# A change to a kernel

A Trainium2 kernel in Tile for eight cores. Each change is traced through the code before it is run; then its result is given, and at the end why.

## The inputs

From the reference program:

~~~python
kernel_name = 'mk_xattn_seq_d1_seqx_r4_473709'
_drawn_inputs = setup_float32
def setup_float32(seed: int=0):
    np.random.seed(seed)
    _w = jnp.asarray
    def _rec_inputs():
        import jax
        import jax.numpy as jnp
        _rk = jax.random.key(0)
        x = -0.000125 + 0.9999 * jax.random.normal(jax.random.fold_in(_rk, 1), (2, 512, 512), jnp.float32)
        _lenS = 512 - jax.random.randint(jax.random.fold_in(_rk, 7), (2,), 0, max(1, 512 // 4) + 1, jnp.int32)
        _lenS2 = 1024 - jax.random.randint(jax.random.fold_in(_rk, 8), (2,), 0, max(1, 1024 // 4) + 1, jnp.int32)
        _ctx_1024P = jax.random.normal(jax.random.fold_in(_rk, 11), (2, 16, 256), jnp.float32)
        _ctx_1024c = jax.random.dirichlet(jax.random.fold_in(_rk, 511), 0.3 * jnp.ones((16,), jnp.float32), (2, 1024))
        _ctx_1024t = jnp.einsum('bsk,bkd->bsd', _ctx_1024c, _ctx_1024P)
        _ctx_1024t = _ctx_1024t * jax.lax.rsqrt(jnp.mean(jnp.square(_ctx_1024t)) + 1e-12) * 0.953939
        ctx_1024 = 4.13588e-05 + 0.999923 * (_ctx_1024t + 0.3 * jax.random.normal(jax.random.fold_in(_rk, 611), (2, 1024, 256), jnp.float32))
        return (x, ctx_1024)
    x, ctx_1024 = _rec_inputs()
    def _L0_xattn_setup():
        import jax, jax.numpy as jnp
        import numpy as np
        EPS = 1e-06
        def _rmsnorm(x, w):
            var = jnp.mean(jnp.square(x), axis=-1, keepdims=True)
            return x * jax.lax.rsqrt(var + EPS) * w
        key = jax.random.key(0)
        ks = jax.random.split(key, 6)
        B, N, M = (4, 1024, 512)
        d_model, memory_dim = (512, 256)
        hidden_states = jax.random.normal(ks[0], (B, N, d_model), dtype=jnp.float32)
        memory = jax.random.normal(ks[1], (B, M, memory_dim), dtype=jnp.float32)
        W_mem = jax.random.normal(ks[2], (d_model, memory_dim), dtype=jnp.float32) / np.sqrt(memory_dim)
        W_gate = jax.random.normal(ks[3], (d_model, 2 * d_model), dtype=jnp.float32) / np.sqrt(2 * d_model)
        b_gate = jax.random.normal(ks[4], (d_model,), dtype=jnp.float32) * 0.01
        norm_w = jnp.ones((d_model,), dtype=jnp.float32)
        return {'hidden_states': hidden_states, 'memory': memory, 'W_mem': W_mem, 'W_gate': W_gate, 'b_gate': b_gate, 'norm_w': norm_w}
    _L0_xattn_all = _L0_xattn_setup()
    _L0_xattn_in = {k: v for k, v in _L0_xattn_all.items() if k in ('W_mem', 'W_gate', 'b_gate', 'norm_w')}
    del _L0_xattn_all
    return {'x': x, 'ctx_1024': ctx_1024, 'L0_xattn_W_mem': _L0_xattn_in['W_mem'], 'L0_xattn_W_gate': _L0_xattn_in['W_gate'], 'L0_xattn_b_gate': _L0_xattn_in['b_gate'], 'L0_xattn_norm_w': _L0_xattn_in['norm_w']}
def setup_float32(seed=0):
    import zlib
    import numpy as np
    out = dict(_drawn_inputs(seed))
    spreads = {'L0_xattn_norm_w': (1.0, 0.2)}
    factors = {'L0_xattn_b_gate': 53.777}
    for name, (base, spread) in spreads.items():
        noise = np.random.default_rng([zlib.crc32(name.encode()), seed]).standard_normal(out[name].shape)
        drawn = base * np.exp(spread * noise) if base else spread * noise
        out[name] = jnp.asarray(drawn.astype(out[name].dtype))
    for name, factor in factors.items():
        out[name] = (out[name] * factor).astype(out[name].dtype)
    return out
def setup_inputs():
    return {k: jnp.asarray(v).astype(jnp.bfloat16) for k, v in setup_float32(0).items()}
~~~

## The kernel

This version passes the check below.

~~~python
import math
import concourse.bass as bass
import concourse.tile as tile
from concourse import mybir
from concourse.kernels.custom_comms.operand import DstId, remote_transfer
from concourse.libnrt import (
    PhysicalAddress,
    get_dma_mask_from_physical,
    logical_to_physical_core_id,
)
BF = mybir.dt.bfloat16
F32 = mybir.dt.float32
ACTF = mybir.ActivationFunctionType
ALU = mybir.AluOpType
AX = mybir.AxisListType.X
ET = mybir.EngineType
P = 128
D = 512
E = 256
M = 1024
EPS = 1e-6
LANES = (7, 8)
FAN = 5
SCALE = 1.0 / (D ** 0.5)
def input_shard_spec():
    return {
        "x": ("core_a", ("core_b", "hbm"), None),
        "ctx_1024": ("core_a", None, None),
        "L0_xattn_W_gate": (("core_b", "hbm"), None),
    }
def phys_of(arm, rank):
    base = arm.logical - arm.logical % 8 - 128 * (arm.logical // 128)
    return logical_to_physical_core_id(base + rank, arm.node_id_4, trn_type="TRN2")
def engines_of(mask):
    return [e for e in range(16) if mask >> e & 1]
def bits(engines):
    return sum(1 << e for e in engines)
def share(tc, cc, sem, src, dst):
    nc = tc.nc
    for arm in tc.SwitchCoreId([ET.Pool]):
        rank = arm.logical % 8
        me = arm.pa.phys
        masks = [get_dma_mask_from_physical(me, phys_of(arm, r)) for r in range(8)]
        taken, transfers = 0, []
        for r in range(rank - rank % 4, rank - rank % 4 + 4):
            if r == rank:
                continue
            use = bits(engines_of(masks[r] & ~taken)[:FAN])
            taken |= use
            pa = PhysicalAddress.from_phys(phys_of(arm, r))
            transfers.append(
                remote_transfer(
                    dst_ids=[DstId(rid=pa.rid, pnc=pa.pnc)], dma_engine_mask=use,
                    remote_sem=sem.sem, src=src, dst=dst[:, rank % 4],
                )
            )
        cc.remote_dma_fused(transfers)
        nc.gpsimd.tensor_copy(dst[:, rank % 4], src)
def kernel(tc, ins, outs):
    nc = tc.nc
    x_d = ins["x"][0]
    ctx_d = ins["ctx_1024"][0]
    wm_d = ins["L0_xattn_W_mem"]
    wg_d = ins["L0_xattn_W_gate"]
    b_d = ins["L0_xattn_b_gate"]
    nw_d = ins["L0_xattn_norm_w"]
    out_d = outs[0]
    with (
        tc.tile_pool(name="sb", bufs=1) as sb,
        tc.tile_pool(name="ps", bufs=1, space=bass.MemoryType.PSUM) as ps,
    ):
        x = sb.tile([P, D], BF, name="x")
        ctx = sb.tile([P, 8, E], BF, name="ctx")
        wm = sb.tile([P, 4, E], BF, name="wm")
        wg = sb.tile([P, 2 * D], BF, name="wg")
        bias = sb.tile([P, D], BF, name="bias")
        nw = sb.tile([P, D], BF, name="nw")
        ident = sb.tile([P, P], BF, name="ident")
        ones = sb.tile([P, P], BF, name="ones")
        junk = sb.tile([P, D], BF, name="junk")
        xT = sb.tile([P, 4, P], BF, name="xT")
        xwT = sb.tile([P, 2, P], BF, name="xwT")
        ctxT = sb.tile([P, 2, M], BF, name="ctxT")
        wms = sb.tile([P, E], BF, name="wms")
        slabw = sb.tile([P, 2, P], BF, name="slabw")
        wallw = sb.tile([P, 4, 2, P], BF, name="wallw")
        slabx = sb.tile([P, 4, P], BF, name="slabx")
        slabm = sb.tile([P, 2, P], BF, name="slabm")
        g2s = sb.tile([P, 4, P], BF, name="g2s")
        wallx = sb.tile([P, 4, 4, P], BF, name="wallx")
        wallm = sb.tile([P, 4, 2, P], BF, name="wallm")
        allf = sb.tile([P, 8, D], BF, name="allf")
        allr = sb.tile([P, 8], F32, name="allr")
        mx = sb.tile([P, 2], F32, name="mx")
        negm = sb.tile([P, 1], F32, name="negm")
        dm = sb.tile([P, 1], F32, name="dm")
        euler = sb.tile([P, 1], F32, name="euler")
        fa = sb.tile([P, 1], F32, name="fa")
        ex = sb.tile([P, M], BF, name="ex")
        expT = sb.tile([P, 8, P], BF, name="expT")
        s2 = sb.tile([P, 3], F32, name="s2")
        s1 = sb.tile([P, 2], F32, name="s1")
        rs = sb.tile([P, 1], BF, name="rs")
        dfa = sb.tile([P, P], BF, name="dfa")
        cas = sb.tile([P, E], BF, name="cas")
        rbs = sb.tile([P, P], F32, name="rbs")
        cT = sb.tile([P, 2, P], BF, name="cT")
        th = sb.tile([P, D], BF, name="th")
        t1 = sb.tile([P, D], BF, name="t1s")
        f = sb.tile([P, D], BF, name="f")
        seen = sb.tile([P, 1], BF, name="seen")
        fw = sb.tile([P, D], BF, name="fw")
        sq = sb.tile([P, D], BF, name="sq")
        ss = sb.tile([P, 1], F32, name="ss")
        v = sb.tile([P, 2], F32, name="v")
        rstd = sb.tile([P, 1], F32, name="rstd")
        o = sb.tile([P, E], BF, name="o")
        on = sb.tile([P, 8, D], BF, name="on")
        collective = tc.collective(
            replica_groups=[list(range(8))], shared_outs=[wallx[:], wallm[:], wallw[:], allf[:], allr[:]],
            sems=7,
        )
        with collective as cc, tc.manual_schedule():
            sem_x, sem_m = cc.sems[0:2]
            sem_w = cc.sems[6]
            sem_f = (cc.sems[2:4], cc.sems[4:6])
            nc.sync.dma_start(out=x[:], in_=x_d[:, :])
            nc.sync.dma_start(out=wg[:, 0:D], in_=wg_d[:, 0:D])
            ctx_r = ctx_d[:, :].rearrange("(p c) e -> p c e", c=8)
            wm_r = wm_d[:, :].rearrange("(c p) e -> p c e", p=P)
            pairs = [slice(2 * q, 2 * q + 2) for q in range(4)]
            nc.sync.dma_start(out=ctx[:, pairs[0], :], in_=ctx_r[:, pairs[0], :])
            nc.sync.dma_start(out=ctx[:, pairs[1], :], in_=ctx_r[:, pairs[1], :])
            nc.sync.dma_start(out=wm[:, pairs[0], :], in_=wm_r[:, pairs[0], :])
            nc.sync.dma_start(out=wm[:, pairs[1], :], in_=wm_r[:, pairs[1], :])
            nc.sync.dma_start(out=ctx[:, pairs[2], :], in_=ctx_r[:, pairs[2], :])
            nc.sync.dma_start(out=ctx[:, pairs[3], :], in_=ctx_r[:, pairs[3], :])
            nc.sync.dma_start(out=wg[:, D : 2 * D], in_=wg_d[:, D : 2 * D])
            for arm in tc.SwitchCoreId([ET.SP]):
                k = arm.logical % 4
                nc.sync.dma_start(out=wms[:], in_=wm_d[k * P : (k + 1) * P, :])
            nc.sync.dma_start(out=nw[:], in_=nw_d[:].unsqueeze(0).to_broadcast([P, D]))
            nc.vector.memset(ones[:], 1.0)
            nc.vector.memset(junk[:], 0.0)
            nc.vector.memset(euler[:], math.e)
            nc.gpsimd.affine_select(
                out=ident[:], in_=ones[:], compare_op=ALU.is_equal, fill=0.0, base=0,
                pattern=[[-1, P]], channel_multiplier=1,
            )
            nc.gpsimd.memset(bias[:], 0.0)
            nc.gpsimd.dma_start(out=bias[0:1, :], in_=b_d[:].unsqueeze(0))
            nc.scalar.preload_act_table(ACTF.Exp)
            warm = ps.tile([P, D], F32, name="warm", tag="g", bufs=1)
            for i in range(13):
                nc.tensor.matmul(
                    warm[:, 0:P], junk[:, 0:P], junk[:, 0:P], start=True, stop=True
                )
            t = ps.tile([P, 4, P], BF, name="t0", tag="tr", bufs=2)
            for c in range(4):
                nc.tensor.transpose(t[:, c, :], x[:, c * P : (c + 1) * P], ident[:])
            nc.vector.tensor_copy(xT[:], t[:])
            def slab_turn(half, dst, tag):
                tw = ps.tile([P, 4, P], BF, name="tw", tag=tag, bufs=2 if tag == "tr" else 1)
                for c in range(4):
                    nc.tensor.transpose(
                        tw[:, c, :], wg[:, (4 * half + c) * P : (4 * half + c + 1) * P], ident[:]
                    )
                nc.scalar.copy(dst, tw[:])
            slab_turn(0, slabx[:], "sl")
            share(tc, cc, sem_x, slabx[:], wallx[:])
            def turn(q):
                tag = ("tr", "tr", "sl", "tr")[q]
                t = ps.tile([P, 2, 2, P], BF, name="t1", tag=tag, bufs=2 if tag == "tr" else 1)
                for eb in range(2):
                    for c in range(2):
                        nc.tensor.transpose(
                            t[:, eb, c, :], ctx[:, q * 2 + c, eb * P : (eb + 1) * P], ident[:]
                        )
                copy = nc.scalar.copy if q == 2 else nc.vector.tensor_copy
                copy(ctxT[:, :, q * E : (q + 1) * E], t[:].rearrange("p b c n -> p b (c n)"))
            turn(0)
            turn(1)
            xw = [
                ps.tile([P, P], F32, name="xw0", tag="misc", bufs=1),
                ps.tile([P, P], F32, name="xw1", tag="mc", bufs=1),
            ]
            for d2 in range(2):
                for eb in range(2):
                    for dc in (2 * d2, 2 * d2 + 1):
                        nc.tensor.matmul(
                            xw[eb][:], wm[:, dc, eb * P : (eb + 1) * P], xT[:, dc, :],
                            start=dc == 0, stop=dc == 3,
                        )
            nc.vector.tensor_scalar_mul(xwT[:, 0, :], xw[0][:], SCALE)
            nc.scalar.mul(xwT[:, 1, :], xw[1][:], SCALE)
            turn(2)
            turn(3)
            sc = [
                ps.tile([P, 512], F32, name="sc0", tag="sc0", bufs=1),
                ps.tile([P, 512], F32, name="sc1", tag="sc1", bufs=1),
            ]
            def scores(h, lo, hi):
                for eb in range(2):
                    nc.tensor.matmul(
                        sc[h][:, lo:hi], xwT[:, eb, :], ctxT[:, eb, h * 512 + lo : h * 512 + hi],
                        start=eb == 0, stop=eb == 1,
                    )
            scores(0, 0, 512)
            nc.vector.tensor_reduce(mx[:, 0:1], sc[0][:], axis=AX, op=ALU.max, negate=True)
            slab_turn(1, g2s[:], "tr")
            scores(1, 0, 256)
            scores(1, 256, 512)
            nc.vector.tensor_reduce(mx[:, 1:2], sc[1][:], axis=AX, op=ALU.max, negate=True)
            nc.vector.tensor_tensor(negm[:], mx[:, 0:1], mx[:, 1:2], op=ALU.min)
            nc.scalar.activation(
                ex[:, 0:512], sc[0][:], ACTF.Exp, bias=mx[:, 0:1], accum_out=s2[:, 0:1]
            )
            nc.gpsimd.tensor_tensor(dm[:], negm[:], mx[:, 0:1], op=ALU.subtract)
            nc.gpsimd.tensor_tensor(fa[:], euler[:], dm[:], op=ALU.pow)
            for k in range(2):
                nc.scalar.activation(
                    ex[:, 512 + k * E : 512 + (k + 1) * E], sc[1][:, k * E : (k + 1) * E],
                    ACTF.Exp, bias=negm[:], accum_out=s2[:, 1 + k : 2 + k],
                )
            g = [
                ps.tile([P, E], F32, name="g0", tag="g", bufs=1),
                ps.tile([P, E], F32, name="g1", tag="misc", bufs=1),
            ]
            for h in range(2):
                nc.tensor.matmul(
                    g[h][:], ones[:], bias[:, h * E : (h + 1) * E], start=True, stop=False
                )
            tm = ps.tile([P, 2, P], BF, name="tm", tag="sl", bufs=1)
            for eb in range(2):
                nc.tensor.transpose(tm[:, eb, :], wms[:, eb * P : (eb + 1) * P], ident[:])
            nc.scalar.mul(slabw[:], tm[:], 0.5)
            mp = ps.tile([P, 2, P], F32, name="mp", tag="mc", bufs=1)
            for eb in range(2):
                for dc in range(4):
                    nc.tensor.matmul(
                        mp[:, eb, :], wm[:, dc, eb * P : (eb + 1) * P], g2s[:, dc, :],
                        start=dc == 0, stop=dc == 3,
                    )
            nc.vector.tensor_copy(slabm[:], mp[:])
            share(tc, cc, sem_m, slabm[:], wallm[:])
            nc.gpsimd.tensor_scalar_mul(dfa[:], ident[:], fa[:])
            share(tc, cc, sem_w, slabw[:], wallw[:])
            cc.wait_inc(sem_x, 3 * FAN, acquire=[wallx[:]])
            def gate_x(h, chunks):
                for k in chunks:
                    nc.tensor.matmul(
                        g[h][:], xT[:, k, :], wallx[:, 2 * h : 2 * h + 2, k, :],
                        start=False, stop=False,
                    )
            gate_x(0, (0, 1))
            def turn_ex(k, tag, copy):
                t = ps.tile([P, 2, P], BF, name="t4", tag=tag, bufs=2 if tag == "tr" else 1)
                for c in range(2):
                    lo = (2 * k + c) * P
                    nc.tensor.transpose(t[:, c, :], ex[:, lo : lo + P], ident[:])
                copy(expT[:, pairs[k], :], t[:])
            turn_ex(0, "tr", nc.vector.tensor_copy)
            turn_ex(1, "tr", nc.vector.tensor_copy)
            gate_x(0, (2, 3))
            gate_x(1, (0, 1))
            ca = ps.tile([P, E], F32, name="ca", tag="sc0", bufs=1)
            def context_a(chunks):
                for c in chunks:
                    nc.tensor.matmul(
                        ca[:], expT[:, c, :], ctx[:, c, :], start=c == 0, stop=c == 3
                    )
            turn_ex(2, "mc", nc.vector.tensor_copy)
            nc.vector.scalar_tensor_tensor(
                s1[:, 0:1], s2[:, 0:1], fa[:], s2[:, 1:2], op0=ALU.mult, op1=ALU.add
            )
            nc.vector.tensor_add(s1[:, 1:2], s1[:, 0:1], s2[:, 2:3])
            context_a((0, 1, 2))
            turn_ex(3, "tr", nc.vector.tensor_copy)
            with nc.allow_low_precision("broadcast through the PE array in bf16"):
                nc.vector.reciprocal(rs[:], s1[:, 1:2])
            context_a((3,))
            for eb in range(2):
                es = slice(eb * P, (eb + 1) * P)
                nc.scalar.copy(cas[:, es], ca[:, es])
            cs = [
                ps.tile([P, P], F32, name="cs0", tag="sc1", bufs=1),
                ps.tile([P, P], F32, name="cs1", tag="tr", bufs=2),
            ]
            def context(eb, chunks):
                for c in chunks:
                    nc.tensor.matmul(
                        cs[eb][:], ctx[:, c, eb * P : (eb + 1) * P], expT[:, c, :],
                        start=c == 4, stop=False,
                    )
            def add_a(eb):
                nc.tensor.matmul(
                    cs[eb][:], cas[:, eb * P : (eb + 1) * P], dfa[:], start=False, stop=True
                )
            context(0, (4,))
            rb = ps.tile([P, P], F32, name="rb", tag="mc", bufs=1)
            nc.tensor.matmul(
                rb[:], rs[:].to_broadcast([P, P]), ident[:], start=True, stop=True
            )
            context(1, (4,))
            nc.vector.tensor_copy(rbs[:], rb[:])
            context(0, (5,))
            context(1, (5,))
            context(0, (6, 7))
            add_a(0)
            nc.vector.tensor_mul(cT[:, 0, :], cs[0][:], rbs[:])
            context(1, (6, 7))
            add_a(1)
            nc.vector.tensor_mul(cT[:, 1, :], cs[1][:], rbs[:])
            gate_x(1, (2, 3))
            cc.wait_inc(sem_m, 3 * FAN, acquire=[wallm[:]])
            mc = [
                ps.tile([P, E], F32, name="mc0", tag="sc0", bufs=1),
                ps.tile([P, E], F32, name="mc1", tag="mc", bufs=1),
            ]
            halves = [slice(0, E), slice(E, D)]
            for h in range(2):
                for eb in range(2):
                    nc.tensor.matmul(
                        g[h][:], cT[:, eb, :], wallm[:, 2 * h : 2 * h + 2, eb, :],
                        start=False, stop=eb == 1,
                    )
                nc.scalar.activation(th[:, halves[h]], g[h][:], ACTF.Tanh, scale=0.5)
            cc.wait_inc(sem_w, 3 * FAN, acquire=[wallw[:]])
            nc.vector.tensor_copy(seen[:], th[:, 0:1])
            for h in range(2):
                for eb in range(2):
                    nc.tensor.matmul(
                        mc[h][:], cT[:, eb, :], wallw[:, 2 * h : 2 * h + 2, eb, :], start=eb == 0, stop=eb == 1
                    )
                nc.vector.scalar_tensor_tensor(
                    t1[:, halves[h]], th[:, halves[h]], 1.0, mc[h][:], op0=ALU.add, op1=ALU.mult
                )
            first, second = halves
            for hs in halves:
                nc.vector.tensor_add(f[:, hs], t1[:, hs], x[:, hs])
            nc.vector.tensor_mul(fw[:, first], f[:, first], nw[:, first])
            nc.scalar.preload_act_table_set("natural_log_exp_and_others")
            nc.scalar.activation(
                sq[:, first], f[:, first], ACTF.Square, scale=D ** -0.5, accum_out=ss[:]
            )
            nc.vector.tensor_tensor_reduce(
                out=sq[:, second], in0=f[:, second], in1=f[:, second],
                scale=1.0 / D, scalar=EPS, op0=ALU.mult, op1=ALU.add, accum_out=v[:, 0:1],
            )
            nc.vector.tensor_mul(fw[:, second], f[:, second], nw[:, second])
            nc.scalar.activation(v[:, 1:2], ss[:], ACTF.Ln, bias=v[:, 0:1])
            nc.scalar.activation(rstd[:], v[:, 1:2], ACTF.Exp, scale=-0.5)
            out_r = out_d[:, :, :].rearrange("b (r p) d -> p (b r) d", p=P)
            for arm in tc.SwitchCoreId([ET.Pool, ET.SP, ET.DVE, ET.Activation]):
                rank = arm.logical % 8
                pd = phys_of(arm, 0)
                pa = PhysicalAddress.from_phys(pd)
                every = engines_of(get_dma_mask_from_physical(arm.pa.phys, pd))
                far = rank // 4
                if rank:
                    def send(dst, src, sem, engines):
                        cc.remote_dma(
                            dst, src, remote_sem=sem, pid=pa.pnc, routing_id=pa.rid,
                            dma_engine_mask=bits(engines),
                        )
                    send(allf[:, rank, first], fw[:, first], sem_f[far][0], every[: LANES[far]])
                    send(allr[:, rank : rank + 1], rstd[:], sem_f[far][0], every[7:8])
                    nc.vector.tensor_scalar_mul(o[:], fw[:, second], rstd[:])
                    send(allf[:, rank, second], o[:], sem_f[far][1], every[:8])
                else:
                    nc.vector.tensor_scalar_mul(on[:, 0, :], fw[:], rstd[:])
                    nc.sync.dma_start(out=out_r[:, 0, :], in_=on[:, 0, :])
                    for far in range(2):
                        slots = slice(4, 8) if far else slice(1, 4)
                        cc.wait_inc(
                            sem_f[far][0], (3 + far) * (LANES[far] + 1),
                            acquire=[allf[:, slots, first], allr[:, slots]],
                        )
                        for r in range(slots.start, slots.stop):
                            mul = nc.scalar.mul if r in (3, 7) else nc.vector.tensor_scalar_mul
                            mul(on[:, r, first], allf[:, r, first], allr[:, r : r + 1])
                        nc.sync.dma_start(out=out_r[:, slots, first], in_=on[:, slots, first])
                    for far in range(2):
                        slots = slice(4, 8) if far else slice(1, 4)
                        cc.wait_inc(
                            sem_f[far][1], (3 + far) * 8, acquire=[allf[:, slots, second]]
                        )
                        nc.sync.dma_start(out=out_r[:, slots, second], in_=allf[:, slots, second])
~~~

## The check

Each version is built for the chip and then run in the instruction-level simulator with its race detector on. The run must end, and the outputs must be finite and agree with the reference within bounds. A version can fail by a data race, a semaphore race, a deadlock, NaN or inf, wrong values, a read of memory that it has not written, or a refusal by the build. The simulator fills memory that was never written with NaN and refuses most reads of bytes that still belong to an earlier tile. Tile gives a tile its slot at its first write; tiles of one tag take their slots in the order in which the code first writes them, while other ready work may be reordered; a deadlock over slots is found when the kernel is built. The race detector takes semaphore waits and drains, with what follows from them, as order. Queue order serves between TensorE's matmuls and transposes, except in the row-tile case below; on another engine it does not order a compute instruction's write after an earlier compute instruction's read, whatever the distance. It also counts as data races, when nothing orders them, two engines on one PSUM bank and 32-partition quadrant, reads included; two matmuls from different row tiles of one tiling mode into one bank and quadrant; and two Pool instructions in which different Q7 cores both read or both write the same 16 partitions, the cores being counted from each operand's start partition. A wait on an engine's compute instruction covers its earlier compute instructions. Most reads of SBUF or PSUM bytes last written under another tensor's name are refused, padding included.

## Change 1, to the kernel above

~~~diff
--- before.py
+++ after.py
@@ -20,7 +20,7 @@
 M = 1024
 EPS = 1e-6
 LANES = (7, 8)
-FAN = 5
+FAN = 4
 SCALE = 1.0 / (D ** 0.5)
 def input_shard_spec():
     return {
@@ -230,10 +230,6 @@
                 nc.tensor.matmul(
                     g[h][:], ones[:], bias[:, h * E : (h + 1) * E], start=True, stop=False
                 )
-            tm = ps.tile([P, 2, P], BF, name="tm", tag="sl", bufs=1)
-            for eb in range(2):
-                nc.tensor.transpose(tm[:, eb, :], wms[:, eb * P : (eb + 1) * P], ident[:])
-            nc.scalar.mul(slabw[:], tm[:], 0.5)
             mp = ps.tile([P, 2, P], F32, name="mp", tag="mc", bufs=1)
             for eb in range(2):
                 for dc in range(4):
@@ -244,7 +240,6 @@
             nc.vector.tensor_copy(slabm[:], mp[:])
             share(tc, cc, sem_m, slabm[:], wallm[:])
             nc.gpsimd.tensor_scalar_mul(dfa[:], ident[:], fa[:])
-            share(tc, cc, sem_w, slabw[:], wallw[:])
             cc.wait_inc(sem_x, 3 * FAN, acquire=[wallx[:]])
             def gate_x(h, chunks):
                 for k in chunks:
@@ -261,6 +256,11 @@
                 copy(expT[:, pairs[k], :], t[:])
             turn_ex(0, "tr", nc.vector.tensor_copy)
             turn_ex(1, "tr", nc.vector.tensor_copy)
+            tm = ps.tile([P, 2, P], BF, name="tm", tag="sl", bufs=1)
+            for eb in range(2):
+                nc.tensor.transpose(tm[:, eb, :], wms[:, eb * P : (eb + 1) * P], ident[:])
+            nc.scalar.mul(slabw[:], tm[:], 0.5)
+            share(tc, cc, sem_w, slabw[:], wallw[:])
             gate_x(0, (2, 3))
             gate_x(1, (0, 1))
             ca = ps.tile([P, E], F32, name="ca", tag="sc0", bufs=1)
~~~

### Trace

1. The diff, hunk by hunk.
 - `FAN = 5` becomes 4. This touches the engine masks in `share` and the three waits of `3 * FAN` on `sem_x`, `sem_m` and `sem_w`.
 - The `tm` block (PSUM tag "sl", `wms`, `slabw`) leaves its place before `mp`.
 - The call `share(..., sem_w, slabw[:], wallw[:])` leaves its place after `dfa`.
 - Both return, unchanged in text, after `turn_ex(1, ...)` and before `gate_x(0, (2, 3))`.

2. Do the counts still match? In `share`, `use = bits(engines_of(masks[r] & ~taken)[:FAN])` is built for the three peers of a group of four. Take rank 0: r = 0 is skipped, r = 1 takes 4 engines, r = 2 takes the next 4 of its mask, r = 3 the next 4, with `taken` growing 4, 8, 12. Ranks 2 and 7 do the same over their own groups. The passing code met waits of 15, so each peer mask yielded five engines even with 10 taken. With 4 each, the taken set only shrinks: the first pick is a prefix of the old one. For a later peer, could the changed picks use up its engines? At most 8 are taken before the third. If all masks are equal they hold at least 15, and 7 remain. If they differ, the last mask's room depends on the mask function, whose body is not printed.

3. That room, more closely. `LANES = (7, 8)` and `every[7:8]` need at least eight engines in a mask towards rank 0. Three picks of five disjoint engines fit within 16 only if the masks are broad. Among equal masks or masks disjoint from each other, four per peer fits wherever five did. No printed line points to another shape.

4. Increment per transfer: `send` over `every[:7]` and `every[7:8]` is awaited as `(3 + far) * (LANES[far] + 1)`, so one engine gives one increment. Each core now receives 3 × 4 = 12 per semaphore, and the wait is `3 * FAN` = 12. Each of the three semaphores gets only one share, so no other increment can meet its wait, and the wait still asks for every one. A smaller partial count cannot pass it.

5. Does the split over four engines lose data? The slab has 128 partitions, and 128 / 4 = 32 rows per engine. `slabx` rows are 1 KiB, `slabm` and `slabw` rows 512 bytes. Shapes of `src` and `dst[:, rank % 4]` do not change.

6. Slots of tag "sl", one buffer. Writers in order were `tw` (half 0), `turn(2)`, `tm`; the order is the same now. `turn(2)` is read by `nc.scalar.copy`, which stands before the Exp activations, so the slot is free long before the new place. No later tile uses "sl". Tag "mc" runs `xw1`, `mp`, `t4`, `rb`, `mc1`, and "tr" keeps its order too. The banks stay g, misc, mc, sc0, sc1, sl and two of tr: eight.

7. Can the open accumulation in `g` be harmed by the moved transposes? They write bank "sl" alone. The Trainium skill's PSUM page says clearing covers the bank and quadrants written, so the bits of `g0` and `g1` stay. The ACT read of `tm` shares no bank with the following `gate_x`; `ca` is in sc0.

8. Is there a cross-core cycle? The moved transposes now follow `cc.wait_inc(sem_x, 12, ...)`. What every core needs there is the peers' x share, issued near the top before any wait. `share(... sem_m ...)` also precedes it. The w share then precedes `cc.wait_inc(sem_m, ...)` and `cc.wait_inc(sem_w, ...)` in the text. No send of x depends on w, so the chain x, w, final is acyclic whichever engine carries the wait.

9. Local order. ACT: Exps read sc0 and sc1, then `nc.scalar.mul(slabw[:], tm[:], 0.5)`, then the `cas` copies, which need `ca` from PE. PE reaches `tm` before `ca`, and `turn_ex` 0 and 1 need DVE copies only. ACT's wait on PE closes without PE waiting on a later ACT step.

10. Pool: x share, `dm`, `fa`, m share, `dfa`, w share. `dfa` keeps its place ahead of the w share and still precedes `add_a`. The local `tensor_copy(dst[:, rank % 4], src)` writes a `wallw` slot no peer writes. `slabw` is written by ACT under that name before the share and never rewritten, so the remote reads have a stable source. `wms` is loaded by the SP arm at the top.

11. Is `wallw` read before it is full? Its first read is the `mc[h]` matmul, after `cc.wait_inc(sem_w, 12, acquire=[wallw[:]])`. Values are the same transposed half-scaled slab, only later.

12. Weighed: the riskiest new thing is the w share behind the x wait, together with the count of 12. The early `share(tc, cc, sem_x, ...)` closes the first and `[:FAN]` with `3 * FAN` closes the second. The unprinted mask function leaves a small residue. The forecast is a pass.

Verdict before the run: it passes the check (chance of passing: 93 in 100).

### Result

The version passed the check.

## Why change 1 passed

A near version read memory that it had not written, or went out of bounds:

~~~text
concourse.bass_interp.WorkerFailure: Worker process crashed during simulation: 2 (exit code 1), 3 (exit code 1), 8 (exit code 1)
Worker 2 raised RuntimeError: Attempt to read data for sbuf tensor slabw_113 (id: 19) accessed memory that's uninitialized
(The other workers' errors are in this exception's `raised`, and on stderr.)
~~~

From that version to this one:

~~~diff
--- before.py
+++ after.py
@@ -241,5 +241,4 @@
             share(tc, cc, sem_m, slabm[:], wallm[:])
             nc.gpsimd.tensor_scalar_mul(dfa[:], ident[:], fa[:])
-            share(tc, cc, sem_w, slabw[:], wallw[:])
             cc.wait_inc(sem_x, 3 * FAN, acquire=[wallx[:]])
             def gate_x(h, chunks):
@@ -262,4 +261,5 @@
                 nc.tensor.transpose(tm[:, eb, :], wms[:, eb * P : (eb + 1) * P], ident[:])
             nc.scalar.mul(slabw[:], tm[:], 0.5)
+            share(tc, cc, sem_w, slabw[:], wallw[:])
             gate_x(0, (2, 3))
             gate_x(1, (0, 1))
~~~

The easiest break was order of tracing: `slabw` must be written before the share that sends it. This version keeps `nc.scalar.mul(slabw[:], tm[:], 0.5)` directly above `share(tc, cc, sem_w, slabw[:], wallw[:])`. The near version differs only in leaving that share after `dfa`, above the scaling. Its message, "sbuf tensor slabw_113 ... accessed memory that's uninitialized", fits those lines: a read traced before the write gains no dependency on it. Whether the remote send or the Pool copy raised it is not stated.

The delay itself is harmless. Here `cc.wait_inc` holds no engine; it binds later users of `wallx`. On PE, `gate_x(0, (0, 1))` reads `wallx` and now stands before the `tm` transposes, so the w share does follow the x slabs. Those were sent by the early `share(tc, cc, sem_x, slabx[:], wallx[:])`, which needs no w data, so no cycle arises. `wallw` is first read by the `mc[h]` matmuls, after its wait is declared.

The counts agree: three peers with four engines each give 12, and each wait asks `3 * FAN` = 12. The rules come from the code, the settled facts about waits, and the message.

On a chip. No chip run of this version is shown, and a pass in the simulator leaves that open.

The trace in hindsight. The forecast was right. Step 10 decided it: `slabw` is written "under that name before the share"; step 12 ranked other risks higher. Step 9 is false in "need DVE copies only": those transposes read `ex`, written on ACT, and `turn_ex(1, ...)` reuses the "tr" slot that the ACT copy into `g2s` reads. Those ACT instructions come earlier, so its conclusion stands. Step 8 left open "whichever engine carries the wait"; the order comes through `gate_x` on PE. Step 2 is wrong that, for differing masks, the last one's room depends on the mask function, and step 12 carries that doubt on. Picking the first four instead of the first five keeps `taken` a subset of the old one after every peer. Each mask yielded five engines outside the old set, so it yields at least four outside the new one, whatever its shape. The recounts of 12 increments, 32 rows per engine and eight banks hold.

To carry over. When a block that produces a send buffer moves later, check that the send moved with it and still stands after the write in the code. Then check that what now precedes the send waits on nothing the send supplies.
